# A change to a kernel

A Trainium2 kernel in raw Bass. Each change is traced through the code before it is run; then its result is given, and at the end why.

## The inputs

From the reference program:

~~~python
kernel_name = 'mk_gnn_resnorm_d4_gnn_r8_11df9a'
~~~

The reference program's inputs, by name, type and shape:

~~~text
x: float32 [6250, 64]
src: int32 [206250]
dst: int32 [206250]
edge_attr_64: float32 [206250, 64]
node_vec1: float32 [6250, 1]
node_vec1_n2: float32 [6250, 1]
L0_gnn_ps_w: float32 [1, 64]
L1_gnn_W1_l: float32 [64, 64]
L1_gnn_b1: float32 [64]
L1_gnn_W1_r: float32 [64, 64]
L1_gnn_W2_l: float32 [64, 64]
L1_gnn_b2: float32 [64]
L1_gnn_W2_r: float32 [64, 64]
L2_gnn_W_self: float32 [64, 64]
L2_gnn_b_self: float32 [64]
L2_gnn_W_s2d: float32 [64, 64]
L2_gnn_b_s2d: float32 [64]
L2_gnn_W_d2s: float32 [64, 64]
L2_gnn_b_d2s: float32 [64]
L3_gnn_W1: float32 [64, 256]
L3_gnn_b1: float32 [256]
L3_gnn_W2: float32 [256, 64]
L3_gnn_b2: float32 [64]
L3_gnn_eps: float32 [1]
~~~

## The kernel

This version passes the check below. Parts that the changes do not touch are left out, as marked.

~~~python
from contextlib import ExitStack
import concourse.bass as bass
from concourse import mybir
F32 = mybir.dt.float32
BF16 = mybir.dt.bfloat16
I32 = mybir.dt.int32
F16 = mybir.dt.float16
FP8 = mybir.dt.float8e4
ALU = mybir.AluOpType
ACT = mybir.ActivationFunctionType
AX = mybir.AxisListType.X
P = 128
N, E, D = 6250, 206250, 64
BN = 125
NB = N // BN
# ... lines 16 to 18 left out
WT = 2
WE = WT * P
KW = NB * WN
BT = 34
BE = BT * P
# ... lines 24 to 32 left out
HW = 3 * D
XW = 2 * D + 1
XP = XW + 1
LOW = 4096.0
PITCH = P
RING = 5
OG = 5
LG = 7
OR = 5
NT = SAMP
DUP = 65536.0
# ... lines 44 to 52 stand in the diff
        return self.base + self.n
    def enter(self, i, per):
        self.start = self.now
        self.per = per
        self.base, self.n = self.start + i * per if per else self.start, 0
# ... lines 58 to 60 left out
def build(nc, x_t, cj_t, ci_t, src, dst, samples, edge_attr, ps_w, w1, b1, w2, b2, w3, w3o, b3s, b3i, b3o,
# ... lines 62 to 66 left out
    bst_dram = nc.dram_tensor("bst_dram", (NB + 2, 1), I32).ap()
# ... lines 68 to 71 left out
    at_dram = nc.dram_tensor("at_dram", (NB, P, NB * PITCH // 2), BF16).ap()
    a_dram = nc.dram_tensor("a_dram", (NB, P, NB * PITCH // 2), BF16).ap()
    with ExitStack() as ctx:
        def sb(name, shape, dt, c=ctx):
            return c.enter_context(nc.sbuf_tensor(name, shape, dt))
# ... lines 77 to 80 left out
        ident_f = sb("ident_f", [P, P], F32)
# ... lines 82 to 85 left out
        ci = sb("ci", [BN, NB], F32)
# ... lines 87 to 93 left out
        bias = sb("bias", [P, 6, D], F32)
        b4 = sb("b4", [P, 2], F32)
        ope = sb("ope", [P, 1], F32)
        epsc = sb("epsc", [P, 1], F32)
# ... lines 98 to 111 left out
        XS = sb("XS", [BN, NB, D], F32)
        with ExitStack() as early:
            EW = sb("EW", [P, 3, WGRP * WE], F32, early)
        XN = sb("XN", [P, 2, NB, XP], F16)
        with ExitStack() as lay0:
            OHW = sb("OHW", [P, OR * LG, BN], F32, lay0)
        XH = sb("XH", [P, NB, HW], BF16)
        RC = sb("RC", [BN, NB], F32)
        KEYT = sb("KEYT", [P, WT, WGRP * P], F32)
        LOT = sb("LOT", [P, WT, WGRP * P], F32)
        keyc = sb("keyc", [P, 2, WT, WB], F32)
        loc = sb("loc", [P, 2, WT, WB], F32)
        srcc = sb("srcc", [P, 2, BT], I32)
        dstc = sb("dstc", [P, 2, BT], I32)
# ... lines 126 to 135 stand in the diff
            T3 = sb("T3", [P, WGRP, WE], F32, pro)
            iota_i = sb("iota_i", [P, KW], I32, pro)
            base_i = sb("base_i", [P, NB], I32, pro)
            ytile = sb("ytile", [BN, NB, D], F32, pro)
            dord = sb("dord", [P, E // P + 1], I32, pro)
# ... lines 141 to 143 left out
        pairs = sb("pairs", [P, RING, NB * PITCH // 2], BF16)
        slots = pairs[:, :, :].bitcast(FP8)
        with ExitStack() as lay0:
            KOH = sb("KOH", [P, OR * WT * OG, KW], BF16, lay0)
            LOH = sb("LOH", [P, OR * WT * OG, P], BF16, lay0)
            ea = sb("ea", [P, 2, BT, D], F32, lay0)
            G = sb("G", [P, 2, BT, D], F32, lay0)
        HS = sb("HS", [BN, NB, D], F32)
# ... lines 152 to 164 left out
        g_got = sb("g_got", [P, D], F32)
        g_msg = sb("g_msg", [P, HW], F32)
        g_acc = sb("g_acc", [P, HW], F32)
        GA = sb("GA", [BN, RING, HW], F32)
        OUTS = sb("OUTS", [BN, NB, D], F32)
# ... lines 170 to 175 stand in the diff
        win_of = [EW[:, k, :].rearrange("p (g e) -> p g e", e=WE) for k in range(3)]
        WDF, WSF, T2 = win_of
        WD, WS = WDF.bitcast(I32), WSF.bitcast(I32)
        samp_i = T1[:, :, :].rearrange("p g e -> p (g e)")[:, 0:SAMP].bitcast(I32)
        samp_f = T3[:, :, :].rearrange("p g e -> p (g e)")[:, 0:SAMP]
# ... lines 181 to 183 left out
        junk = slots[:, RING - 1, :]
        in_x, in_w, in_samp = sem("in_x"), sem("in_w"), sem("in_samp")
        iota_done = sem("iota_done")
        dve_step = sem("dve_step")
# ... lines 188 to 193 left out
        gz = {n: sem("gen_" + n) for n in ("start", "prep", "edge", "step", "index", "dot", "sig", "msg", "sum",
                                           "added", "next", "block_in", "mv", "sd", "x1", "mask")}
# ... lines 196 to 219 left out
        mv_ready = sem("mv_ready")
        sd_ready = sem("sd_ready")
        x3_ready = sem("x3_ready")
        slot_in = [sem(f"slot_in{u}") for u in range(RING)]
        slot_used = [sem(f"slot_used{u}") for u in range(RING)]
        agg_taken = sem("agg_taken")
        row_ready = sem("row_ready")
        mt_ready = sem("mt_ready")
        ts_ready = sem("ts_ready")
        h1_ready = sem("h1_ready")
        h1_out = sem("h1_out")
        o_ready = sem("o_ready")
# ... lines 232 to 238 left out
        GR, LR = WB // OG, -(-BT // LG)
# ... lines 240 to 246 left out
        COLS = 2
        NG = NB // RING
        PREPS = [NG + 1] + [NG + 1] * 5
        F_OF = {0: 0, 1: 1, 3: 2, 4: 3}
# ... lines 251 to 256 stand in the diff
        def need(e, s, v):
            if not isinstance(v, int) or v > 0:
                e.wait_ge(s, v)
        block = ctx.enter_context(nc.Block())
        @block.vector
        def _(e):
            st = Count(dve_step)
            def step(ins, wait=True):
                v = st(ins)
# ... lines 266 to 273 stand in the diff
            step(e.tensor_copy(iota_f[:, :], iota_i[:, 0:BN + 3]), False)
            step(e.tensor_copy(ident_b[:, :], ident_f[:, :]), False)
            step(e.tensor_copy(base[:, :], base_i[:, :]), False)
            step(e.memset(epsc[:, :], LN_EPS), False)
# ... lines 278 to 281 left out
            for g in range(TCOLS):
                step(e.tensor_scalar(mask, samp_f, thr[:, g:g + 1], None, ALU.is_lt))
                step(e.tensor_reduce(cnt[:, g:g + 1], mask, AX, ALU.add))
            step(e.tensor_scalar(rowf[:, :], cnt[:, :], 1.0, 0.0, ALU.subtract, ALU.max))
            step(e.tensor_copy(rowi[:, :], rowf[:, :]))
            V["rows"] = st.now
            e.wait_ge(in_x, 48)
            step(e.tensor_tensor(ytile[:, :, :], XS[:, :, :], cj[:, :].unsqueeze(2).to_broadcast([BN, NB, D]), ALU.mult), False)
            V["y"] = st.now
            e.wait_ge(in_w, 16 * 15)
            step(e.tensor_scalar(W3[0:D, :], W3[0:D, :], 0.5, None, ALU.mult), False)
            step(e.tensor_scalar(W3o[:, :], W3o[:, :], 0.5, None, ALU.mult), False)
            step(e.tensor_scalar(ope[:, :], ope[:, :], 1.0, None, ALU.add), False)
            step(e.tensor_tensor(bias[:, 3, :], bias[:, 3, :], bias[:, 4, :], ALU.add))
            step(e.scalar_tensor_tensor(bias[:, 2, :], bias[:, 3, :], 0.5, bias[:, 2, :], ALU.mult, ALU.add))
            e.wait_ge(low_in, 16 * TCOLS)
            step(e.tensor_copy(low, low_i))
            step(e.tensor_tensor(low, low, thr[:, :].unsqueeze(2).to_broadcast([P, TCOLS, P]), ALU.is_lt))
            step(e.tensor_reduce(below[:, :], low, AX, ALU.add))
            step(e.scalar_tensor_tensor(below[:, :], rowf[:, :], float(P), below[:, :], ALU.mult, ALU.add))
            step(e.tensor_copy(starts[:, :], below[:, :]), False)
            step(e.tensor_scalar(bstart[:, :], below[:, WGRP:TCOLS], float(E - BE), None, ALU.min))
            V["starts"] = st.now
# ... lines 305 to 308 left out
            step(e.tensor_scalar(T2, T2, MAGIC, None, ALU.subtract))
            step(e.scalar_tensor_tensor(T1[:, :, :], T2, -float(BN), T1[:, :, :], ALU.mult, ALU.add), False)
            step(e.tensor_copy(T3[:, :, :], WD))
            step(e.tensor_tensor(T3[:, :, :], T3[:, :, :], thr[:, 0:WGRP].unsqueeze(2).to_broadcast([P, WGRP, WE]), ALU.subtract))
            step(e.tensor_scalar(WDF, T3[:, :, :], 0.0, FAR, ALU.is_lt, ALU.mult), False)
            step(e.tensor_scalar(WSF, T3[:, :, :], WN - 0.5, FAR, ALU.is_gt, ALU.mult))
            step(e.scalar_tensor_tensor(T3[:, :, :], T2, float(WN), T3[:, :, :], ALU.mult, ALU.add))
            step(e.tensor_tensor(T3[:, :, :], T3[:, :, :], WDF, ALU.add))
            step(e.tensor_tensor(T3[:, :, :], T3[:, :, :], WSF, ALU.add))
            V["keys"] = st.now
# ... lines 319 to 323 left out
            step(e.tensor_reduce(over[:, CHK * NB:CHK * NB + 1], dgt[:, :], AX, ALU.add), False)
            step(e.tensor_reduce(over[0:1, CHK * NB + 1:CHK * NB + 2], dendf[:, 0:TAIL - 1], AX, ALU.add), False)
            e.wait_ge(next_in, 32)
            step(e.tensor_tensor(nxt[:, 0:WGRP], nxt[:, 0:WGRP], below[:, 0:WGRP], ALU.subtract), False)
            step(e.tensor_copy(total[0:NB, 0:1], bstart[0:NB, :]))
            step(e.tensor_tensor(nxt[0:NB, WGRP:TCOLS], nxt[0:NB, WGRP:TCOLS], total[0:NB, 0:1], ALU.subtract), False)
            step(e.tensor_scalar(nxt[:, 0:WGRP], nxt[:, 0:WGRP], float(WE), 0.0, ALU.subtract, ALU.max))
            step(e.tensor_scalar(over[0:NB, CHK * NB + 3:CHK * NB + 4], nxt[0:NB, WGRP:TCOLS], float(BE), 0.0, ALU.subtract, ALU.max), False)
            step(e.tensor_reduce(over[:, CHK * NB + 2:CHK * NB + 3], nxt[:, 0:WGRP], AX, ALU.add), False)
            step(e.memset(XN[:, :, :, 0:XW - 1], 0.0), False)
            step(e.memset(XN[:, :, :, XW - 1:XP], 1.0), False)
            e.wait_ge(y_stored, 16)
            e.wait_ge(col_ready, NBAT)
            step(e.memset(pairs[:, 0:4, :], 0.0))
            V["slots"] = st.now
            ohr, owr, taken = Count(oh_ready), Count(ow_ready), Count(h0_taken)
            mvr, x3r = Count(mv_ready), Count(x3_ready)
# ... lines 341 to 358 stand in the diff
                step(e.tensor_tensor(R[:, :], v, row[:, 0:D], ALU.subtract))
                x3r(e.tensor_scalar(row[:, D:2 * D], R[:, :], LOW, None, ALU.mult))
            dotr, spl = Count(dot_ready), Count(split_ready)
            counts = (st, mvr, x3r, aggt, ot, rowr, outr, spl, taken, ohr, owr, dotr)
            def loop(trips, body, grow):
                with e.Fori(0, trips) as i:
                    for c, n in zip(counts, grow):
                        c.enter(i, n)
                    body(i)
                    for c in counts:
# ... lines 369 to 375 stand in the diff
                normed(at(XS, j))
                split(at(XS, j), j)
            def build_turn(i, first=False):
                for b in range(2):
# ... lines 380 to 382 left out
                    step(e.tensor_scalar(dlc[:, b, :], dstc[:, b, :], base[:, bass.ds(j, 1)], None, ALU.subtract), False)
                    step(e.tensor_tensor(ea[:, b, :, :], ea[:, b, :, :], psw[:, :].unsqueeze(1).to_broadcast([P, BT, D]), ALU.mult))
                    dotr(e.tensor_reduce(pac[:, b, :], ea[:, b, :, :], AX, ALU.add))
                    e.wait_ge(cols, COLS * (j + 1))
                    for g in range(GR):
                        n = b * GR + g
                        need(e, win_ready, NBK * (2 * GR * i + n - OR + 1))
                        for w in range(OG):
                            for h in range(WT):
                                t = (n % OR * OG + w) * WT + h
                                W = g * OG + w
                                e.tensor_scalar(KOH[:, t, :], iota_key[:, :], keyc[:, b, h, W:W + 1], None, ALU.is_equal)
                                ins = e.tensor_scalar(LOH[:, t, :], iota_key[:, 0:P], loc[:, b, h, W:W + 1], None, ALU.is_equal)
                        ohr(ins)
                        if g == 1 and not first:
                            rows_done(j - 2)
                    e.wait_ge(sig_ready, j + 1)
                    for g in range(LR):
                        n = b * LR + g
                        need(e, ow_used, 2 * LR * i + n - OR + 1)
                        for q in range(min(LG, BT - g * LG)):
                            t = g * LG + q
                            ins = e.tensor_scalar(OHW[:, (n % OR) * LG + q, :], iota_f[:, 0:BN], dlc[:, b, t:t + 1],
                                                  pac[:, b, t:t + 1], ALU.is_equal, ALU.mult)
                        owr(ins)
# ... lines 408 to 420 left out
            e.tensor_reduce(total[:, 0:1], over[:, :], AX, ALU.add).then_inc(total_ready, 1)
            e.wait_ge(total_sum, 1)
            e.tensor_scalar(slow[:, :], PS[0:1, 7, 0:1], 0.0, None, ALU.is_gt).then_inc(slow_ready, 1)
# ... lines 424 to 426 left out
            def gstep(ins):
                e.wait_ge(gz["step"], gs(ins))
                settled(e)
            def general_sums(c, swap, count):
# ... lines 431 to 433 left out
                with e.Fori(0, NT) as t:
# ... lines 435 to 440 left out
                    gstep(e.tensor_copy(g_farf[:, :], g_far[:, :]))
                    gstep(e.tensor_copy(g_nearf[:, :], g_near[:, :]))
                    gstep(e.tensor_copy(g_rowf[:, :], g_row[:, :]))
                    gstep(e.tensor_scalar(g_c[:, 0:1], (g_farf if swap else g_nearf)[:, :], N - 0.5, None, ALU.is_lt))
                    gstep(e.tensor_scalar(g_idx[:, 0:1], g_farf[:, :], N - 1.0, None, ALU.min))
                    gstep(e.tensor_scalar(g_idx[:, 1:2], g_nearf[:, :], N - 1.0, None, ALU.min))
                    gstep(e.tensor_scalar(g_same[:, :], g_rowf[:, :], g_nearf[:, 0:1], None, ALU.is_equal))
                    gstep(e.tensor_tensor(g_tmp[:, :], g_same[:, :], g_before[:, :], ALU.mult))
                    gstep(e.tensor_reduce(g_c[:, 1:2], g_tmp[:, :], AX, ALU.add))
                    e.scalar_tensor_tensor(g_idx[:, 2:3], g_c[:, 1:2], DUP, g_nearf[:, :], ALU.mult, ALU.add).then_inc(gz["index"], 1)
                    if c == 0:
                        gstep(e.tensor_tensor(g_edge[:, :], g_edge[:, :], psw[:, :], ALU.mult))
                        e.tensor_reduce(g_c[:, 2:3], g_edge[:, :], AX, ALU.add).then_inc(gz["dot"], 1)
                        e.wait_ge(gz["sig"], t + 1)
                        settled(e)
                        gstep(e.tensor_tensor(g_c[:, 3:4], g_c[:, 2:3], g_c[:, 0:1], ALU.mult))
                    weight = g_c[:, 3:4] if c == 0 else g_c[:, 0:1]
                    if count:
                        gstep(e.tensor_copy(g_msg[:, 2 * D:2 * D + 1], g_c[:, 0:1]))
                    else:
                        gstep(e.memset(g_msg[:, 2 * D:2 * D + 1], 0.0))
                    e.wait_ge(gz_rows[c], 32 * (t + 1))
                    settled(e)
                    e.tensor_scalar(g_msg[:, 0:D], g_got[:, :], weight, None, ALU.mult).then_inc(gz["msg"], 1)
                    e.wait_ge(gz["sum"], n)
                    settled(e)
                    e.tensor_tensor(g_acc[:, :], g_acc[:, :], PS[:, 6, 0:HW], ALU.add).then_inc(gz["added"], 1)
                    e.wait_ge(gz["added"], n)
                    gs.leave(NT)
            with e.If(general > 0):
                general_sums(0, False, False)
                with e.Fori(0, NB) as j:
# ... lines 473 to 494 stand in the diff
                    mark(rowr, e.tensor_scalar(MX[:, u, 0:D], AG[:, 0:D], inv, None, ALU.mult))
# ... lines 496 to 544 stand in the diff
            e.iota(base_i[:, :], pattern=[[BN, NB]], base=0, channel_multiplier=0)
            e.iota(thr_i[:, 0:WGRP], pattern=[[WN * P, WGRP]], base=0, channel_multiplier=WN)
            e.iota(thr_i[:, WGRP:TCOLS], pattern=[[0, 1]], base=0, channel_multiplier=BN)
            e.memset(lowt[:, :], LOW)
            e.memset(ident_f[:, :], 0.0).then_inc(iota_done, 1)
            e.wait_ge(iota_done, 1)
            e.affine_select(out=ident_f[:, :], in_=ident_f[:, :], compare_op=ALU.not_equal, fill=1.0,
                            base=0, pattern=[[-1, P]], channel_multiplier=1).then_inc(iota_done, 1)
            def gather(to, table, index, axis, s):
                e.indirect_dma_start(out=to, out_offset=None, in_=table,
                                     in_offset=bass.IndirectOffsetOnAxis(ap=index, axis=axis)).then_inc(s, 16)
            e.wait_ge(dve_step, V["rows"])
            for g in range(TCOLS):
                gather(low_i[:, g, :], dst_rows, rowi[:, g:g + 1], 0, low_in)
            e.wait_ge(dve_step, V["starts"])
            for g in range(WGRP):
                gather(WD[:, g, :], dst_flat, starts[:, g:g + 1], 1, win_in)
                gather(WS[:, g, :], src_flat, starts[:, g:g + 1], 1, win_in)
            e.wait_ge(y_stored, 16)
            def rows_turn(i):
                for b in range(2):
                    e.wait_ge(src_in[b], 16 * (i + 1))
                    need(e, ow_used, LR * (2 * i + b - 1))
                    settled(e)
                    for t in range(BT):
                        gather(G[:, b, t, :], y_dram, srcc[:, b, t:t + 1], 0, rows_in[b])
            rows_turn(0)
            with e.Fori(0, NB // 2 - 1) as i:
# ... lines 573 to 600 left out
            for f, p in enumerate((0, 1, 3)):
# ... lines 602 to 605 left out
                with e.Fori(0, NB) as j:
# ... lines 607 to 611 left out
                    to = (XH[0:BN, here, :] if p == 0 else XN[0:BN, 0 if p == 1 else 1, here, :]).rearrange("p a d -> p (a d)")
                    def step(ins):
                        e.wait_ge(pool_step, st(ins))
                        settled(e)
# ... lines 616 to 627 left out
            with e.Fori(0, NG) as g:
                e.wait_ge(out_ready, RING * (g + 1))
                e.dma_start(outv[:, bass.ds(RING * g, RING), :], OUTS[:, bass.ds(RING * g, RING), :]).then_inc(out_stored, 16)
            e.wait_ge(out_stored, 16 * NG)
        @block.sync
        def _(e):
            e.dma_start(samp_i, samples.rearrange("(a s) -> a s", a=1).to_broadcast([P, SAMP])).then_inc(in_samp, 16)
            e.dma_start(XS[:, :, :], x_t).then_inc(in_x, 16)
            e.dma_start(cj[:, :], cj_t).then_inc(in_x, 16)
            e.dma_start(ci[:, :], ci_t).then_inc(in_x, 16)
            e.dma_start(psw[:, :], ps_w.to_broadcast([P, D])).then_inc(in_w, 16)
            with nc.allow_non_contiguous_dma(reason="a bias as a column"):
                for to, frm in ((W1[:, :], w1), (W2[:, :], w2), (W3[:, :], w3), (W3o[:, :], w3o), (W4a[:, :], w4a),
                                (W4b[:, :, :], w4b.rearrange("(c k) n -> k c n", c=2)),
                                (b4[:, :], b4a.rearrange("(c k) -> k c", c=2))):
                    e.dma_start(to, frm).then_inc(in_w, 16)
            for n, v in enumerate((b1, b2, b3s, b3i, b3o, b4b)):
                e.dma_start(bias[:, n, :], v.rearrange("(a d) -> a d", a=1).to_broadcast([P, D])).then_inc(in_w, 16)
            e.dma_start(ope[:, :], eps.rearrange("(a d) -> a d", a=1).to_broadcast([P, 1])).then_inc(in_w, 16)
# ... lines 647 to 650 left out
            e.wait_ge(dve_step, V["y"])
            e.dma_start(y_dram.rearrange("(b p) d -> p b d", p=BN), ytile[:, :, :]).then_inc(y_stored, 16)
            e.wait_ge(dve_step, V["starts"])
            e.dma_start(bst_dram, bstart[0:NB + 2, :]).then_inc(bst_stored, 16)
            e.wait_ge(bst_stored, 16)
            def load_edges(i, b):
# ... lines 657 to 659 left out
                first = e.value_load(bst_dram[bass.ds(j, 1), :], min_val=0, max_val=E - BE)
                e.dma_start(srcc[:, b, :], src[bass.ds(first, BE)].rearrange("(p t) -> p t", t=BT)).then_inc(src_in[b], 16)
                need(e, ow_used, LR * (j - 1))
                e.dma_start(dstc[:, b, :], dst[bass.ds(first, BE)].rearrange("(p t) -> p t", t=BT)).then_inc(ed_in[b], 16)
                e.dma_start(ea[:, b, :, :], edge_attr[bass.ds(first, BE), :].rearrange("(p t) d -> p t d", t=BT)).then_inc(ed_in[b], 16)
            def store_turn(i):
                for b in range(2):
# ... lines 667 to 669 left out
                    e.dma_start(at_dram[bass.ds(j, 1), :, :].rearrange("a p n -> (a p) n"), pairs[:, b, :]).then_inc(at_stored[b], 16)
                    e.wait_ge(tr_out, TROUT * (j + 1))
                    e.dma_start(a_dram[bass.ds(j, 1), :, :].rearrange("a p n -> (a p) n"), pairs[:, 2 + b, :]).then_inc(a_stored[b], 16)
# ... lines 673 to 685 left out
            def load_turn(p, g):
                for u in range(RING):
                    need(e, slot_used[u], g + NG * p)
                    if p == 3:
                        rows = NB // RING
                        w = RING * PITCH // 2
                        to = pairs[:, u, :].rearrange("p (j n) -> p j n", n=w)
                        frm = a_dram[rows * u:rows * (u + 1), :, bass.ds(g * w, w)].rearrange("j p n -> p j n")
                    else:
                        to = pairs[:, u, :]
                        frm = at_dram[bass.ds(RING * g + u, 1), :, :].rearrange("a p n -> (a p) n")
                    e.dma_start(to, frm).then_inc(slot_in[u], 16)
            def general_sums(c, near, far):
                e.wait_ge(gz["start"], c + 1)
                for k in range(NG):
                    e.dma_start(sum_dram[k * RING * BN:(k + 1) * RING * BN, :].rearrange("(b p) d -> p b d", p=BN), GA[:, :, :]).then_inc(gz["prep"], 16)
# ... lines 702 to 705 left out
                def edges(t, rows):
                    e.wait_ge(gz["next"], (NT + 1) * c + t + 1)
                    at = bass.ds(t * P, P)
                    e.dma_start(g_far[:, :], far[at].rearrange("(p a) -> p a", a=1)).then_inc(gz_in[c], 16)
                    e.dma_start(g_near[:, :], near[at].rearrange("(p a) -> p a", a=1)).then_inc(gz_in[c], 16)
                    e.dma_start(g_row[:, :], near[at].rearrange("(a p) -> a p", a=1).to_broadcast([P, P])).then_inc(gz_in[c], 16)
                    if c == 0:
                        e.dma_start(g_edge[0:rows, :], edge_attr[bass.ds(t * P, rows), :]).then_inc(gz["edge"], 16)
# ... lines 714 to 719 left out
            with e.If(general > 0):
                e.dma_start(XS[:, :, :], x_t).then_inc(gz["prep"], 16)
                general_sums(0, dst, src)
                e.dma_start(GA[:, 0, :], sum_dram[0:BN, :]).then_inc(gz["block_in"], 16)
                with e.Fori(1, NB) as j:
                    e.wait_ge(gz["x1"], j)
                    e.dma_start(GA[:, 0, :], sum_dram[bass.ds(j * BN, BN), :]).then_inc(gz["block_in"], 16)
                e.wait_ge(gz["x1"], NB)
            for p in range(5):
                with e.If(general > 0):
# ... lines 730 to 732 left out
                    def sums_turn(g):
                        for u in range(RING):
                            need(e, slot_used[u], g + NG * p)
                            e.dma_start(GA[:, u, :], sum_dram[bass.ds((RING * g + u) * BN, BN), :]).then_inc(slot_in[u], 16)
                    sums_turn(0)
                    with e.Fori(1, NG) as g:
                        sums_turn(g)
                with e.Else():
                    load_turn(p, 0)
                    with e.Fori(0, NG - 1) as g:
                        load_turn(p, g + 1)
        @block.scalar
        def _(e):
            for n, (a, h, items) in enumerate(batches):
                e.wait_ge(col_ready, n + 1)
                to = (KEYT, LOT)[a][:, h, items[0] * P:(items[-1] + 1) * P]
                e.activation(to, PS[:, n % 2, 0:len(items) * P], ACT.Copy).then_inc(col_out, 1)
            e.wait_ge(col_out, NBAT)
            e.wait_ge(dve_step, V["slots"])
            def windows(j, b):
                need(e, oh_ready, GR * (j - 1))
                window = bass.ds(j * WB, WB)
                e.activation(keyc[:, b, :, :], KEYT[:, :, window], ACT.Copy).then_inc(cols, 1)
# ... lines 756 to 762 stand in the diff
                    windows(j + 1, 1 - b)
                    e.wait_ge(dot_ready, j + 1)
                    e.activation(pac[:, b, :], pac[:, b, :], ACT.Sigmoid).then_inc(sig_ready, 1)
                    need(e, at_stored[b], 16 * i)
                    need(e, over_kept, j - 1)
                    slot = slots[:, b, :].rearrange("p (h c) -> p h c", c=PITCH)[:, :, 0:BN].rearrange("p h (w l) -> p w h l", l=WN)
                    for g in range(GR):
                        for k, ws in enumerate(BANKS):
                            e.wait_ge(win_ready, WOUT * j + NBK * g + k + 1)
                            w = OG * g + ws[0]
                            settled(e)
                            e.activation(slot[:, w:w + len(ws), :, :],
                                         PS[:, k, 0:len(ws) * KW].rearrange("p (w h l) -> p w h l", h=NB, l=WN),
                                         ACT.Copy, saturate=False).then_inc(win_out, 1)
                    need(e, a_stored[b], 16 * i)
                    slot = slots[0:BN, 2 + b, :].rearrange("p (h c) -> p h c", c=PITCH)
                    for n in range(TROUT):
                        h0, h1 = TB * n, min(TB * n + TB, NB)
                        e.wait_ge(tr_ready, TROUT * j + n + 1)
                        bank = PS[0:BN, 3 + (b * TROUT + n) % 2, :].rearrange("p (h c) -> p h c", c=PITCH)
                        settled(e)
                        e.activation(slot[:, h0:h1, :], bank[:, 0:h1 - h0, :], ACT.Copy, saturate=False).then_inc(tr_out, 1)
                        if n == TSPLIT[2] - 1 and not (first and b == 0):
                            deviation(j - 1)
                        if n + 1 in TSPLIT:
                            k = TSPLIT.index(n + 1) - 1
                            cw = NB * PITCH // CHK
                            need(e, checked, CHK * (j - 1) + k + 1)
                            settled(e)
                            e.activation(junk[:, k * cw:(k + 1) * cw], slots[:, b, k * cw:(k + 1) * cw], ACT.Relu, bias=most[:, 0:1],
                                         saturate=False, accum_out=overc[:, b, k:k + 1]).then_inc(checked, 1)
                    e.wait_ge(checked, CHK * (j + 1))
                    e.activation(over[:, bass.ds(j * CHK, CHK)], overc[:, b, :], ACT.Copy).then_inc(over_kept, 1)
            windows(0, 0)
            build_turn(0, True)
            with e.Fori(0, NB // 2 - 1) as i:
# ... lines 799 to 801 left out
            general = e.value_load(slow[0:1, 0:1], min_val=0, max_val=1)
            with e.If(general > 0):
                with e.Fori(0, NT) as t:
                    e.wait_ge(gz["dot"], t + 1)
# ... lines 806 to 814 stand in the diff
                        k = D if p == 4 else P
                        e.activation(TS[0:k, 0, 0:BN], PS[0:k, 5, 0:BN], ACT.Copy).then_inc(ts_ready, 1)
                        if p == 3:
                            e.activation(TS[0:D, 1, 0:BN], PS[0:D, 5, P:P + BN], ACT.Copy).then_inc(ts_ready, 1)
                        if p == 4:
# ... lines 820 to 828 stand in the diff
            for n, (a, h, items) in enumerate(batches):
                if n >= 2:
                    e.wait_ge(col_out, n - 1)
                for k, it in enumerate(items):
                    frm = (T3, T1)[a][:, it, h * P:(h + 1) * P]
                    ins = e.transpose(PS[:, n % 2, k * P:(k + 1) * P], frm, ident_f[:, :])
                ins.then_inc(col_ready, 1)
            e.wait_ge(col_out, NBAT)
            def build_turn(i):
                for b in range(2):
                    j = 2 * i + b
                    for g in range(GR):
                        n = b * GR + g
                        e.wait_ge(oh_ready, GR * j + g + 1)
                        for k, ws in enumerate(BANKS):
                            need(e, win_out, WOUT * j + NBK * (g - 1) + k + 1)
                            for q, w in enumerate(ws):
                                for h in range(WT):
                                    t = (n % OR * OG + w) * WT + h
                                    ins = e.matmul(PS[:, k, q * KW:(q + 1) * KW], LOH[:, t, :], KOH[:, t, :], start=h == 0, stop=h == WT - 1)
                            ins.then_inc(win_ready, 1)
                    need(e, h0_taken, j - 1)
                    e.wait_ge(rows_in[b], 16 * BT * (i + 1))
                    for g in range(LR):
                        e.wait_ge(ow_ready, LR * j + g + 1)
                        for q in range(min(LG, BT - g * LG)):
                            t = g * LG + q
                            ins = e.matmul(PS[0:BN, 5 + b, 0:D], OHW[:, ((b * LR + g) % OR) * LG + q, :], G[:, b, t, :],
                                           start=t == 0, stop=t == BT - 1)
                        ins.then_inc(ow_used, 1)
                        e.wait_ge(win_out, WOUT * (j + 1))
                        for n in range(*TSPLIT[g:g + 2]):
                            need(e, tr_out, TROUT * j + n - 1)
                            settled(e)
                            bank = PS[:, 3 + (b * TROUT + n) % 2, :]
                            for k, h in enumerate(range(TB * n, min(TB * n + TB, NB))):
                                ins = e.matmul(bank[:, k * PITCH:(k + 1) * PITCH], slots[:, b, h * PITCH:(h + 1) * PITCH], ident_b[:, :],
                                               start=True, stop=True)
                            ins.then_inc(tr_ready, 1)
            build_turn(0)
            with e.Fori(0, NB // 2 - 1) as i:
                build_turn(i + 1)
            e.wait_ge(total_ready, 1)
            e.matmul(PS[0:1, 7, 0:1], total[:, 0:1], total[:, 1:2], start=True, stop=True).then_inc(total_sum, 1)
            e.wait_ge(slow_ready, 1)
            general = e.value_load(slow[0:1, 0:1], min_val=0, max_val=1)
            def general_sums(c):
                with e.Fori(0, NT) as t:
                    e.wait_ge(gz["msg"], NT * c + t + 1)
                    e.matmul(PS[:, 6, 0:HW], g_same[:, :], g_msg[:, :], start=True, stop=True).then_inc(gz["sum"], 1)
            with e.If(general > 0):
                general_sums(0)
# ... lines 881 to 887 stand in the diff
                            j = RING * (g - 1) + u
                            ts = 2 if p == 3 else 1
                            if p == 1:
                                e.wait_ge(row_ready, j + 1)
                            else:
                                e.wait_ge(agg_taken, NB * p + j + 1)
                            need(e, ts_ready, TS0[p] + ts * j)
                            if p == 4:
                                settled(e)
                                e.transpose(PS[0:D, 5, 0:BN], MX[:, u, 0:D], ident_f[0:BN, 0:BN]).then_inc(mt_ready, 1)
                            else:
                                ins = e.transpose(PS[:, 5, 0:BN], MX[:, u, :], ident_f[0:BN, 0:BN])
                                if p == 3:
                                    ins = e.transpose(PS[0:D, 5, P:P + BN], MO[:, u, :], ident_f[0:BN, 0:BN])
                                ins.then_inc(mt_ready, 1)
# ... lines 903 to 925 stand in the diff
                        if gather:
                            products(0, NB // 2)
                        if fin and p == 4:
                            e.wait_ge(ts_ready, TS0[p] + j + 1)
                            need(e, h1_out, 2 * j)
                            for c in range(2):
                                ins = e.matmul(PS[:, 6, c * P:c * P + BN], W4a[:, c * P:(c + 1) * P], TS[0:D, 0, 0:BN], start=True, stop=True)
                            ins.then_inc(h1_ready, 1)
                        if gather:
                            products(NB // 2, NB)
                        if fin:
                            need(e, o_taken, NB * f + j)
                            o = PS[0:BN, 7, 0:D]
                            if p == 4:
                                e.wait_ge(h1_out, 2 * (j + 1))
                                e.matmul(o, H1[:, 0, :], W4b[:, 0, :], start=True, stop=False)
                                ins = e.matmul(o, H1[:, 1, :], W4b[:, 1, :], start=False, stop=True)
                            else:
                                e.wait_ge(ts_ready, TS0[p] + ts * (j + 1))
                                W = (W1, W2, None, W3)[p]
                                ins = e.matmul(o, TS[:, 0, 0:BN], W[:, :], start=True, stop=p != 3)
                                if p == 3:
                                    ins = e.matmul(o, TS[0:D, 1, 0:BN], W3o[:, :], start=False, stop=True)
                            ins.then_inc(o_ready, 1)
# ... lines 950 to 958 stand in the diff
                    general_sums(p + 1)
                    turns(False)
                with e.Else():
                    turns(True)
# ... lines 963 to 1001 left out
~~~

## The check

Each version is built for the chip and then run in the instruction-level simulator with its race detector on. The run must end, and the outputs must be finite and agree with the reference within bounds. A version can fail by a data race, a semaphore race, a deadlock, NaN or inf, wrong values, a read of memory that it has not written, or a refusal by the build. The simulator fills memory that was never written with NaN and refuses most reads of bytes that still belong to an earlier tile. The race detector takes semaphore waits and drains, with what follows from them, as order. Queue order serves between TensorE's matmuls and transposes, except in the row-tile case below; on another engine it does not order a compute instruction's write after an earlier compute instruction's read, whatever the distance. It also counts as data races, when nothing orders them, two engines on one PSUM bank and 32-partition quadrant, reads included; two matmuls from different row tiles of one tiling mode into one bank and quadrant; and two Pool instructions in which different Q7 cores both read or both write the same 16 partitions, the cores being counted from each operand's start partition. A wait on an engine's compute instruction covers its earlier compute instructions. Most reads of SBUF or PSUM bytes last written under another tensor's name are refused, padding included.

## Change 1, to the kernel above

~~~diff
--- before.py
+++ after.py
@@ -44,9 +44,9 @@
 class Count:
     def __init__(self, sem):
         self.sem, self.base, self.n = sem, 0, 0
-    def __call__(self, ins):
-        ins.then_inc(self.sem, 1)
-        self.n += 1
+    def __call__(self, ins, by=1):
+        ins.then_inc(self.sem, by)
+        self.n += by
         return self.base + self.n
     @property
     def now(self):
@@ -126,10 +126,10 @@
         dlc = sb("dlc", [P, 2, BT], F32)
         pac = sb("pac", [P, 2, BT], F32)
         lnst = sb("lnst", [BN, 6], F32)
-        lnmv = sb("lnmv", [BN, 2], F32)
-        lnsd = sb("lnsd", [BN, 1], F32)
-        lnrs = sb("lnrs", [BN, 1], F32)
-        Z = sb("Z", [BN, D], F32)
+        lnmv = sb("lnmv", [BN, RING, 2], F32)
+        lnsd = sb("lnsd", [BN, RING], F32)
+        lnrs = sb("lnrs", [BN, RING], F32)
+        Z = sb("Z", [BN, RING, D], F32)
         R = sb("R", [BN, D], F32)
         with ExitStack() as pro:
             T1 = sb("T1", [P, WGRP, WE], F32, pro)
@@ -170,6 +170,8 @@
         MX = sb("MX", [BN, RING, 2 * D], F32)
         MO = sb("MO", [BN, RING, D], F32)
         AG = sb("AG", [BN, D + 2], F32)
+        AL = sb("AL", [BN, RING, D], F32)
+        AC = sb("AC", [BN, 2, RING], F32)
         TS = sb("TS", [P, 2, P], F32)
         H1 = sb("H1", [P, 2, BN], F32)
         PS = ctx.enter_context(nc.psum_tensor("PS", [P, 8, 512], F32))
@@ -251,6 +253,9 @@
         TS0 = {0: 0, 1: NB, 3: 2 * NB, 4: 4 * NB}
         NORM0 = {1: NB, 3: 2 * NB, 4: 3 * NB}
         X_IN = (XN[:, 0], XH, XN[:, 0], XN[:, 0], XN[:, 1])
+        GROUP_STEPS = 6
+        def COL(p, odd):
+            return {3: 0 if odd else 256, 4: 256}.get(p, 0)
         X_NEED = (NB, 2 * NB, 3 * NB, 3 * NB, 4 * NB)
         def settled(e):
             e.sem_inc(settled_waits, 1)
@@ -266,8 +271,8 @@
                 if wait:
                     e.wait_ge(dve_step, v)
                 return v
-            def mark(c, ins):
-                v = c(ins)
+            def mark(c, ins, by=1):
+                v = c(ins, by)
                 e.wait_ge(c.sem, v)
             e.wait_ge(iota_done, 2)
             step(e.tensor_copy(iota_key[:, :], iota_i[:, :]), False)
@@ -341,18 +346,15 @@
             aggt, ot, rowr, outr = Count(agg_taken), Count(o_taken), Count(row_ready), Count(out_ready)
             def at(t, j):
                 return t[:, bass.ds(j, 1), :].rearrange("p a d -> p (a d)")
-            def statistics():
-                step(e.bn_stats(lnst[:, :], Z[:, :]))
+            def statistics(u=0):
+                step(e.bn_stats(lnst[:, :], Z[:, u, :]))
                 settled(e)
-                mvr(e.bn_aggr(lnmv[:, :], lnst[:, :]))
+                mvr(e.bn_aggr(lnmv[:, u, :], lnst[:, :]))
             def normed(to, last=None):
                 e.wait_ge(sd_ready, mvr.now)
-                step(e.reciprocal(lnrs[:, :], lnsd[:, :]))
-                ins = e.tensor_scalar(to, Z[:, :], lnmv[:, 0:1], lnrs[:, 0:1], ALU.subtract, ALU.mult)
+                step(e.reciprocal(lnrs[:, 0:1], lnsd[:, 0:1]))
+                ins = e.tensor_scalar(to, Z[:, 0, :], lnmv[:, 0, 0:1], lnrs[:, 0:1], ALU.subtract, ALU.mult)
                 mark(last, ins) if last else step(ins)
-            def layer_norm(to, last=None):
-                statistics()
-                normed(to, last)
             def split(v, j):
                 row = XN[0:BN, 0, bass.ds(j, 1), :].rearrange("p a d -> p (a d)")
                 step(e.tensor_copy(row[:, 0:D], v))
@@ -369,7 +371,7 @@
                         c.leave(trips)
             def rows_stats(j, b):
                 e.wait_ge(ow_used, LR * (j + 1))
-                mark(taken, e.scalar_tensor_tensor(Z[:, :], PS[0:BN, 5 + b, 0:D], ci[:, bass.ds(j, 1)], at(XS, j),
+                mark(taken, e.scalar_tensor_tensor(Z[:, 0, :], PS[0:BN, 5 + b, 0:D], ci[:, bass.ds(j, 1)], at(XS, j),
                                                    ALU.mult, ALU.add))
                 statistics()
             def rows_done(j):
@@ -473,22 +475,23 @@
                     gs.enter(j, 4)
                     e.wait_ge(gz["block_in"], 16 * (j + 1))
                     settled(e)
-                    gstep(e.scalar_tensor_tensor(Z[:, :], GA[:, 0, 0:D], ci[:, bass.ds(j, 1)], at(XS, j), ALU.mult, ALU.add))
-                    gstep(e.bn_stats(lnst[:, :], Z[:, :]))
+                    gstep(e.scalar_tensor_tensor(Z[:, 0, :], GA[:, 0, 0:D], ci[:, bass.ds(j, 1)], at(XS, j), ALU.mult, ALU.add))
+                    gstep(e.bn_stats(lnst[:, :], Z[:, 0, :]))
                     settled(e)
-                    e.bn_aggr(lnmv[:, :], lnst[:, :]).then_inc(gz["mv"], 1)
+                    e.bn_aggr(lnmv[:, 0, :], lnst[:, :]).then_inc(gz["mv"], 1)
                     e.wait_ge(gz["sd"], j + 1)
                     settled(e)
-                    gstep(e.reciprocal(lnrs[:, :], lnsd[:, :]))
-                    gstep(e.tensor_scalar(at(XS, j), Z[:, :], lnmv[:, 0:1], lnrs[:, 0:1], ALU.subtract, ALU.mult))
+                    gstep(e.reciprocal(lnrs[:, 0:1], lnsd[:, 0:1]))
+                    gstep(e.tensor_scalar(at(XS, j), Z[:, 0, :], lnmv[:, 0, 0:1], lnrs[:, 0:1], ALU.subtract, ALU.mult))
                     e.sem_inc(gz["x1"], 1)
                     gs.leave(NB)
             def gather_in(p, j, u):
-                inv = AG[:, D + 1:D + 2] if p == 3 else RC[:, bass.ds(j, 1)]
-                if p in (0, 3):
+                inv = RC[:, bass.ds(j, 1)]
+                off = COL(p, 0)
+                if p == 0:
                     step(e.tensor_scalar(AG[:, D:D + 1], PS[0:BN, u, 2 * D:XW], 1.0, None, ALU.max))
                     step(e.reciprocal(inv, AG[:, D:D + 1]))
-                high = PS[0:BN, u, 0:D]
+                high = PS[0:BN, u, off:off + D]
                 if p == 1:
                     step(e.tensor_copy(MX[:, u, D:2 * D], at(HS, j)), False)
                     mark(aggt, e.tensor_reduce(AG[:, 0:D], PS[0:BN, u, 0:HW].rearrange("p (q d) -> p d q", d=D), AX, ALU.add))
@@ -496,49 +499,78 @@
                     return
                 if p == 4:
                     step(e.scalar_tensor_tensor(AG[:, 0:D], at(XS, j), ope[0:BN, 0:1], high, ALU.mult, ALU.add))
-                    mark(aggt, e.scalar_tensor_tensor(MX[:, u, 0:D], PS[0:BN, u, D:2 * D], 1.0 / LOW, AG[:, 0:D], ALU.mult, ALU.add))
+                    mark(aggt, e.scalar_tensor_tensor(MX[:, u, 0:D], PS[0:BN, u, off + D:off + 2 * D], 1.0 / LOW, AG[:, 0:D], ALU.mult, ALU.add))
                     return
                 step(e.tensor_scalar(AG[:, 0:D], PS[0:BN, u, D:2 * D], inv, 1.0 / LOW, ALU.mult, ALU.mult))
                 if p == 0:
                     step(e.tensor_copy(MX[:, u, D:2 * D], at(XS, j)), False)
                     to = MX[:, u, 0:D]
-                elif p == 2:
+                else:
                     to = at(HS, j)
-                else:
-                    step(e.tensor_copy(MX[:, u, 0:D], at(HS, j)), False)
-                    step(e.tensor_copy(MX[:, u, D:2 * D], at(XS, j)), False)
-                    to = MO[:, u, :]
                 mark(aggt, e.scalar_tensor_tensor(to, high, inv, AG[:, 0:D], ALU.mult, ALU.add))
-            def finish(p, j):
+            def group_in(p, g, off):
+                group = bass.ds(RING * g, RING)
+                S = PS[0:BN, 0:RING, off:off + XW]
+                step(e.tensor_copy(MX[:, :, 0:D], HS[:, group, :]), False)
+                step(e.tensor_copy(MX[:, :, D:2 * D], XS[:, group, :]), False)
+                e.wait_ge(slot_used[RING - 1], NG * p + g + 1)
+                settled(e)
+                step(e.tensor_scalar(AC[:, 0, :], S[:, :, 2 * D], 1.0, None, ALU.max))
+                step(e.reciprocal(AC[:, 1, :], AC[:, 0, :]))
+                inv = AC[:, 1, :].unsqueeze(2).to_broadcast([BN, RING, D])
+                step(e.tensor_tensor(AL[:, :, :], S[:, :, D:2 * D], inv, ALU.mult), False)
+                step(e.tensor_tensor(MO[:, :, :], S[:, :, 0:D], inv, ALU.mult))
+                mark(aggt, e.scalar_tensor_tensor(MO[:, :, :], AL[:, :, :], 1.0 / LOW, MO[:, :, :], ALU.mult, ALU.add), RING)
+            def finish(p, j, u, prev):
                 n = {0: 0, 1: 1, 3: 2, 4: 5}[p]
-                mark(ot, e.tensor_tensor(Z[:, :], PS[0:BN, 7, 0:D], bias[0:BN, n, :], ALU.add))
+                if prev and p != 0:
+                    up = (u - 1) % RING
+                    e.wait_ge(sd_ready, mvr.now)
+                    v = step(e.reciprocal(lnrs[:, up:up + 1], lnsd[:, up:up + 1]), False)
+                e.wait_ge(o_ready, NB * F_OF[p] + j + 1)
+                mark(ot, e.tensor_tensor(Z[:, u, :], PS[0:BN, 7, 0:D], bias[0:BN, n, :], ALU.add))
                 if p == 0:
-                    mark(spl, e.tensor_scalar(at(HS, j), Z[:, :], 0.0, None, ALU.max))
+                    mark(spl, e.tensor_scalar(at(HS, j), Z[:, u, :], 0.0, None, ALU.max))
                     return
-                step(e.tensor_tensor(Z[:, :], Z[:, :], at(XS, j), ALU.add))
-                layer_norm(at(XS if p < 4 else OUTS, j), outr if p == 4 else spl)
+                if prev:
+                    e.wait_ge(dve_step, v)
+                    normalise(p, j - 1, up)
+                step(e.tensor_tensor(Z[:, u, :], Z[:, u, :], at(XS, j), ALU.add))
+                statistics(u)
+            def normalise(p, j, u):
+                (outr if p == 4 else spl)(e.tensor_scalar(at(XS if p < 4 else OUTS, j), Z[:, u, :], lnmv[:, u, 0:1], lnrs[:, u:u + 1],
+                                                          ALU.subtract, ALU.mult))
             GROW = {0: (4, 0, 0, 1, 1, 0, 0, 1), 1: (1 + 3, 1, 0, 1, 1, 1, 0, 1), 2: (1, 0, 0, 1, 0, 0, 0, 0),
-                    3: (5 + 3, 1, 0, 1, 1, 0, 0, 1), 4: (1 + 3, 1, 0, 1, 1, 0, 1, 0)}
+                    3: (3, 1, 0, 1, 1, 0, 0, 1), 4: (1 + 3, 1, 0, 1, 1, 0, 1, 0)}
             for p in range(5):
-                def turn(g, gather, fin, p=p):
+                def turn(g, gather, fin, odd=0, p=p, first=False):
                     for u in range(RING):
                         if gather and p != 3:
                             e.wait_ge(slot_used[u], NG * p + g + 1)
                             gather_in(p, RING * g + u, u)
                         if fin:
-                            j = RING * (g - 1) + u
-                            e.wait_ge(o_ready, NB * F_OF[p] + j + 1)
-                            finish(p, j)
+                            finish(p, RING * (g - 1) + u, u, not (first and u == 0))
                     if gather and p == 3:
-                        e.wait_ge(slot_used[RING - 1], NG * p + g + 1)
-                        for u in range(RING):
-                            gather_in(p, RING * g + u, u)
+                        group_in(p, g, COL(p, odd))
                 with e.If(general > 0):
                     general_sums(p + 1, p == 3, p in (0, 3))
                 turn(0, True, False)
-                loop(NG - 1, lambda i: turn(i + 1, True, p != 2), tuple(RING * n for n in GROW[p]) + (0,) * 4)
+                turn(1, True, p != 2, 1, first=True)
+                grow = tuple(RING * n for n in GROW[p]) + (0,) * 4
+                if p == 3:
+                    grow = tuple(2 * n for n in (grow[0] + GROUP_STEPS,) + grow[1:])
+                    def both(i):
+                        turn(2 * i + 2, True, True, 0)
+                        turn(2 * i + 3, True, True, 1)
+                    loop(NG // 2 - 1, both, grow)
+                else:
+                    loop(NG - 2, lambda i: turn(i + 2, True, p != 2), grow)
                 if p != 2:
                     turn(NG, False, True)
+                if p in (1, 3, 4):
+                    e.wait_ge(sd_ready, mvr.now)
+                    step(e.reciprocal(lnrs[:, RING - 1:RING], lnsd[:, RING - 1:RING]))
+                    normalise(p, NB - 1, RING - 1)
         @block.gpsimd
         def _(e):
             e.iota(iota_i[:, :], pattern=[[1, KW]], base=0, channel_multiplier=0)
@@ -756,7 +788,7 @@
                 e.activation(loc[:, b, :, :], LOT[:, :, window], ACT.Copy).then_inc(cols, 1)
             def deviation(j):
                 e.wait_ge(mv_ready, j + 1)
-                e.activation(lnsd[:, :], lnmv[:, 1:2], ACT.Sqrt, bias=epsc[0:BN, 0:1]).then_inc(sd_ready, 1)
+                e.activation(lnsd[:, 0:1], lnmv[:, 0, 1:2], ACT.Sqrt, bias=epsc[0:BN, 0:1]).then_inc(sd_ready, 1)
             def build_turn(i, first=False):
                 for b in range(2):
                     j = 2 * i + b
@@ -806,9 +838,12 @@
                     e.activation(g_c[:, 2:3], g_c[:, 2:3], ACT.Sigmoid).then_inc(gz["sig"], 1)
                 with e.Fori(0, NB) as j:
                     e.wait_ge(gz["mv"], j + 1)
-                    e.activation(lnsd[:, :], lnmv[:, 1:2], ACT.Sqrt, bias=epsc[0:BN, 0:1]).then_inc(gz["sd"], 1)
+                    e.activation(lnsd[:, 0:1], lnmv[:, 0, 1:2], ACT.Sqrt, bias=epsc[0:BN, 0:1]).then_inc(gz["sd"], 1)
             for p in (0, 1, 3, 4):
-                with e.Fori(0, NG) as g:
+                def spread(j, u, p=p):
+                    e.wait_ge(mv_ready, NORM0[p] + j + 1)
+                    e.activation(lnsd[:, u:u + 1], lnmv[:, u, 1:2], ACT.Sqrt, bias=epsc[0:BN, 0:1]).then_inc(sd_ready, 1)
+                def out_turn(g, first, p=p, spread=spread):
                     for u in range(RING):
                         j = RING * g + u
                         e.wait_ge(mt_ready, NB * F_OF[p] + j + 1)
@@ -820,9 +855,13 @@
                             e.wait_ge(h1_ready, j + 1)
                             for c in range(2):
                                 e.activation(H1[:, c, :], PS[:, 6, c * P:c * P + BN], ACT.Identity, bias=b4[:, c:c + 1]).then_inc(h1_out, 1)
-                        if p != 0:
-                            e.wait_ge(mv_ready, NORM0[p] + j + 1)
-                            e.activation(lnsd[:, :], lnmv[:, 1:2], ACT.Sqrt, bias=epsc[0:BN, 0:1]).then_inc(sd_ready, 1)
+                        if p != 0 and not (first and u == 0):
+                            spread(j - 1, (u - 1) % RING)
+                out_turn(0, True)
+                with e.Fori(1, NG) as g:
+                    out_turn(g, False)
+                if p != 0:
+                    spread(NB - 1, RING - 1)
         @block.tensor
         def _(e):
             e.wait_ge(dve_step, V["keys"])
@@ -881,7 +920,8 @@
             for p in range(5):
                 x3 = X_IN[p]
                 wide = {0: XW, 1: HW, 2: 2 * D, 3: XW, 4: 2 * D}[p]
-                def turn(g, gather, fin, fast, p=p, x3=x3, wide=wide):
+                def turn(g, gather, fin, fast, odd=0, p=p, x3=x3, wide=wide):
+                    off = COL(p, odd)
                     for u in range(RING):
                         if fin:
                             f = F_OF[p]
@@ -903,23 +943,23 @@
                         if gather:
                             e.wait_ge(slot_in[u], 16 * (NG * p + g + 1))
                             if p == 3:
-                                if u == 0:
-                                    e.wait_ge(agg_taken, NB * p + RING * g)
+                                if u == 0 and not (isinstance(g, int) and g == 0):
+                                    e.wait_ge(agg_taken, NB * p + RING * (g - 1))
                             else:
                                 need(e, agg_taken, NB * p + RING * g + u - RING + 1)
                             settled(e)
                         def products(a, b):
                             if not fast:
                                 if b == NB:
-                                    e.matmul(PS[0:BN, u, 0:wide], ident_f[0:BN, 0:BN], GA[:, u, 0:wide], start=True, stop=True).then_inc(slot_used[u], 1)
+                                    e.matmul(PS[0:BN, u, off:off + wide], ident_f[0:BN, 0:BN], GA[:, u, 0:wide], start=True, stop=True).then_inc(slot_used[u], 1)
                                 return
                             for n in range(a, b):
                                 if p == 3:
                                     k, q = n // RING, n % RING
-                                    m = e.matmul(PS[:, q, 0:wide], slots[:, u, n * PITCH:(n + 1) * PITCH], x3[:, u * (NB // RING) + k, 0:wide],
+                                    m = e.matmul(PS[:, q, off:off + wide], slots[:, u, n * PITCH:(n + 1) * PITCH], x3[:, u * (NB // RING) + k, 0:wide],
                                                  start=u == 0 and k == 0, stop=u == RING - 1 and k == NB // RING - 1)
                                 else:
-                                    m = e.matmul(PS[:, u, 0:wide], slots[:, u, n * PITCH:(n + 1) * PITCH], x3[:, n, 0:wide],
+                                    m = e.matmul(PS[:, u, off:off + wide], slots[:, u, n * PITCH:(n + 1) * PITCH], x3[:, n, 0:wide],
                                                  start=n == 0, stop=n == NB - 1)
                             if b == NB:
                                 m.then_inc(slot_used[u], 1)
@@ -950,9 +990,14 @@
                 e.wait_ge(x3_ready, X_NEED[p])
                 def turns(fast, p=p, turn=turn):
                     turn(0, True, False, fast)
-                    turn(1, True, p != 2, fast)
-                    with e.Fori(0, NG - 2) as i:
-                        turn(i + 2, True, p != 2, fast)
+                    turn(1, True, p != 2, fast, 1)
+                    if p == 3:
+                        with e.Fori(0, NG // 2 - 1) as i:
+                            turn(2 * i + 2, True, True, fast, 0)
+                            turn(2 * i + 3, True, True, fast, 1)
+                    else:
+                        with e.Fori(0, NG - 2) as i:
+                            turn(i + 2, True, p != 2, fast)
                     if p != 2:
                         turn(NG, False, True, fast)
                 with e.If(general > 0):
~~~

### Trace

**Step 1. Hunks in order.**
- `Count.__call__` and `mark` take `by`.
- `lnmv`, `lnsd`, `lnrs`, `Z` gain a RING axis. `AL` and `AC` are new.
- `COL(p, odd)` gives a PSUM column offset: p 3 even 256, odd 0; p 4 256; else 0. `GROUP_STEPS = 6`.
- `statistics`, `normed`, `rows_stats` and the general path index slot 0. `layer_norm` goes.
- `gather_in` loses p 3 and `group_in` replaces it, adding RING to `agg_taken` at once.
- `finish` normalises block j-1 during block j; `normalise` is new.
- The vector loops are re-split, with `both` for p 3 and a tail normalise.
- Scalar: `spread(j - 1)` runs after block j's copies, with a tail.
- Tensor: `off` in every aggregation matmul. For p 3 the `agg_taken` wait falls from `NB * p + RING * g` to `NB * p + RING * (g - 1)`, and vanishes at g = 0. Turns are unrolled by two.

**Step 2. Step counts of the loops.** NB = 50, NG = 10, RING = 5. For p 3, `finish` does reciprocal, add of XS and bn_stats: three `step` calls per block. `group_in` does two copies, tensor_scalar, reciprocal and two tensor_tensor: six. A turn makes 5·3 + 6 = 21, and `both` makes 42, which is `2 * (grow[0] + GROUP_STEPS)`. `agg_taken` grows 5 per turn, 10 per `both`, as in GROW. Trips: `NG // 2 - 1` = 4, so turns 2 to 9, then turn 10. For p 1, one gather step and three finish steps give 4, which matches `1 + 3`. The counts agree.

**Step 3. Can the delayed normalise deadlock?** Vector `finish` of block j waits `sd_ready` for j-1. Scalar performs `spread(j - 1)` after the TS copy of block j, which waits `mt_ready` from tensor's transpose of j. That transpose waits `row_ready` or `agg_taken` for block j, signalled a turn earlier, so it does not need `finish(j-1)`. It also needs `ts_ready`, which is scalar's own progress. In p 4 the H1 activations precede `spread` and wait `h1_ready`, which needs TS and earlier H1 output only. The o matmul of j waits `o_taken` for j-1, which was marked before its statistics. No cycle is found. The tail `spread(NB - 1, 4)` meets the tail `e.wait_ge(sd_ready, mvr.now)`.

**Step 4. Reuse of `lnst`, `lnrs`, `Z`.** `bn_stats` of block j rewrites `lnst` after `bn_aggr` of j-1 read it. Scalar waited on that `bn_aggr` through `mv_ready` before raising `sd_ready`, and vector has waited on `sd_ready` by then. `Z[:, u]` is rewritten five blocks after `normalise` reads it. Dozens of `step` waits on later vector instructions lie between, and a wait covers earlier instructions of that engine. The reciprocal's `v` is waited before `normalise`. These hold.

**Step 5. New operands of `group_in`.** `S = PS[0:BN, 0:5, off:off + 129]` ends at 385 of 512 columns. `tensor_tensor(AL, S, inv)` has one PSUM and one SBUF input, which is legal by the Trainium skill's PSUM page (at most one PSUM tensor input). `AC`, `AL`, `MO` are written before they are read, with a wait on the last writer by the next `step` or `mark`. `MX` is overwritten before the `slot_used` wait, but vector has already seen `o_ready` for the previous group's last block, which follows its transposes on TensorE. Closed.

**Step 6. Does tensor's group g in p 3 touch banks while vector reads group g-1?** Even groups use columns 256 to 384 and odd ones 0 to 128, of the same banks 0 to 4. Different columns do not help: the skill's PSUM page states that collisions go by bank and quadrant, disjoint columns included, and the check counts them. Turn 1: the gather wait asks `agg_taken >= 150 + 0`, which alone would allow it. But `fin` runs first at u = 0, with `e.wait_ge(agg_taken, NB * p + j + 1)` = 151. `group_in(0)` moves `agg_taken` from 150 to 155 in one increment on its last instruction, and its earlier PSUM reads are covered. So the matmuls of turn 1 come after all reads of group 0. The same holds for turn 5 (171 needs 175) and turn 9 (191 needs 195). The weakened wait is closed there by `fin`.

**Step 7. And turn 0 of p 3, where `fin` is False?** The condition `not (isinstance(g, int) and g == 0)` drops the wait altogether. The earlier line asked `agg_taken >= 150`, all of pass 2 read. What else orders pass 2's last reads?
- Pass 2 tensor, g = 9, u = 4 needs `agg_taken >= 100 + 45 + 4 - 5 + 1` = 145, so only blocks 0 to 44 are known to be read.
- Vector then executes `gather_in(2, 45..49, u)` with `tensor_scalar(AG, PS[0:BN, u, D:2 * D], ...)` and `scalar_tensor_tensor(to, high, ...)`, reading banks 0 to 4. Block 49 reads bank 4 after `slot_used[4]`.
- Tensor goes on to p 3: `e.wait_ge(x3_ready, X_NEED[p])` with X_NEED[3] = 150, the same value pass 2 already passed. It gives nothing about pass 2's reads.
- `slot_in[0] >= 16 * 31` follows sync's load, which waits `slot_used[0] >= 30`. That is TensorE's own increment, with no vector in the chain.
- `settled(e)` only increments a semaphore.
- Pass 2 has no fin, so no transpose or `o_taken` wait stands between.

The first product loop, u = 0, has n = 0 to 49 with q = n % 5, so n = 4 already writes bank 4, `PS[:, 4, 256:385]`, all four quadrants. Vector may be reading `PS[0:125, 4, 0:128]` then. Nothing orders these two.

**Step 8. Is the overlap real in time too?** Slot 0 is released when g = 9, u = 0 of pass 2 ends, four 50-matmul products before bank 4 is complete, so its load is probably already in. Tensor would reach n = 4 a few hundred nanoseconds after `slot_used[4]`, while vector's first of two dependent reads of bank 4 is only starting. So an overlap is likely, and order is absent on any schedule.

**Step 9. Entry of p 4.** Turn 0, u = 0 needs `agg_taken >= 200 - 4` = 196; p 3's last increment goes 195 to 200, so all reads of p 3 are covered. This boundary holds.

**Step 10. Weighing.** The counts, the delayed normalise, the operands and later p 3 turns hold. The forecast is a PSUM bank race between pass 2's final vector reads and the first matmuls of pass 3, where the removed wait was the only order visible. The hidden lines could only matter if they held a pass barrier, and the printed body between the passes shows none.

Verdict before the run: it fails with a data race (chance of passing: 6 in 100).

### Result

The version failed with a data race.

~~~text
PsumBankConflict: PSUM bank conflict (core 0): PE WRITE(PS) and the earlier DVE READ(PS) both use PSUM bank 0, partitions 0-31, and nothing orders them: the earlier instruction is DVE instruction #8216 and engine PE is only synchronized with DVE instructions through #8214.
Prior Instruction I-2395 : DVE TensorScalarPtr out=[dt.float32@HS_set:R[DVE_tmp_2393][[3200, 125], [1, 64]]] in=[dt.float32@PS_set:[[4096, 125], [1, 64]], dt.float32@RC_set:R[DVE_tmp_2382][[50, 125], [1, 1]], dt.float32@AG_set:[[66, 125], [1, 64]]] op0=AluOpType.mult reverse0=False op1=AluOpType.add reverse1=False apply_transpose=False is_tensor_scalar_addr=False is_scalar_tensor_tensor=True is_tensor_tensor_scan=False negate_second_output=False  update:S[agg_taken]++1
Current Instruction I-11249 :  PE Matmult out=[dt.float32@PS_set+256:[[4096, 128], [1, 129]]] in=[dt.float16@XN_set:[[13000, 128], [1, 129]], dt.float8e4@pairs_set:[[32000, 128], [1, 128]]] start_tensor_calc=True stop_tensor_calc=False tile_size=(128, 128) tile_position=(0, 0) 
~~~

## Trying a fix

Step 7 found it. PE's write at `PS_set+256` starts group 0 of pass 3; DVE #8216 reads bank 0 for `HS` in pass 2, while PE knows DVE only through #8214. Turn 0 must again wait for `agg_taken` at 150, before its first matmul.

~~~diff
--- before.py
+++ after.py
@@ -944,6 +944,6 @@
                             e.wait_ge(slot_in[u], 16 * (NG * p + g + 1))
                             if p == 3:
-                                if u == 0 and not (isinstance(g, int) and g == 0):
-                                    e.wait_ge(agg_taken, NB * p + RING * (g - 1))
+                                if u == 0:
+                                    e.wait_ge(agg_taken, NB * p + (0 if isinstance(g, int) and g == 0 else RING * (g - 1)))
                             else:
                                 need(e, agg_taken, NB * p + RING * g + u - RING + 1)
~~~

At 150 every `gather_in` of pass 2 has raised `agg_taken` on its last PSUM read, so banks 0 to 4 are free. Those reads need only pass 2's own `slot_used`, so no cycle arises, and no count changes. Later turns keep the relaxed wait and are held by the `fin` wait. The remaining risk is a fault of the delayed normalise or of `group_in` that the early stop hid. Chance of passing: 85 in 100.

The patched version passed the check.

The run confirms the cure: the race is gone, and the delayed `normalise` and `group_in` pass too; the patched version was not run on a chip. It gives up only the start of pass 3's products beside pass 2's last reads. A wait next to `X_NEED[p]` for pass 3 would also do. The relaxed wait for later turns frees nothing, as `fin` already asks for more.

## Why change 1 failed

The check counts unordered accesses by two engines to one PSUM bank and 32-partition quadrant as a race, different columns included. Before the change, `NB * p + RING * g` asked for 150 at pass 3's turn 0 and so covered blocks 45 to 49. A chip is exposed too: the PSUM page says that such an overlap raises `PSUM_COLLISION` and spoils reads. Whether these accesses overlap in time was not run.

The trace in hindsight. The forecast was right, by the real cause. Step 7 decided it. It illustrated the race with bank 4, while the message names the earlier write to bank 0, which its range "banks 0 to 4" includes.

Step 4 is false in "Dozens of `step` waits on later vector instructions lie between": the printed code gives 14 waits in `finish`, `mark` and the wait on `v` included, and at most 8 more from the gathers. Its "five blocks after `normalise` reads it" is also false: `normalise` of block j runs in `finish` of block j + 1, so the rewrite comes four blocks after the read. Its closure stands, and the patched version's pass agrees.

Step 1 is false in listing `statistics` among those that index slot 0: it indexes slot `u`, and `finish` calls it as `statistics(u)`. Step 3's "so it does not need `finish(j-1)`" is false for pass 3 at u = 0: there `group_in`, which raises `agg_taken` for block j, follows `finish` of block j - 1 in the vector program. Its "only" for `h1_ready` is false too, since in turns that gather, the waits on `slot_in` and `agg_taken` stand before the H1 matmuls in TensorE's program. No cycle follows: `finish` of block j - 1 waits `sd_ready` only for j - 2, and that `agg_taken` wait asks for no more than the one before the transpose of j.

Step 8's "few hundred nanoseconds" and "probably" are guesses that no run shows.

To carry over. When a change moves accumulation to other columns and relaxes a wait, check every trip, the first of each pass included, against the other engine's earlier accesses to the same banks, since two engines must be ordered by bank and 32-partition quadrant, not by column.
